# A change to a kernel

A Trainium2 kernel in Tile for eight cores. Each change is traced through the code before it is run; then its result is given, and at the end why.

## The inputs

From the reference program:

~~~python
kernel_name = 'mk_adj_resnorm_d2_adj_r2_73db6b'
~~~

The reference program's inputs, by name, type and shape, before any split over the cores:

~~~text
x: bfloat16 [8, 1024, 256]
adj: bfloat16 [1024, 1024]
L0_gnn_Wq: bfloat16 [256, 256]
L0_gnn_Wk: bfloat16 [256, 256]
L0_gnn_Wv: bfloat16 [256, 256]
L1_gnn_Wq: bfloat16 [256, 256]
L1_gnn_bq: bfloat16 [256]
L1_gnn_Wk: bfloat16 [256, 256]
L1_gnn_bk: bfloat16 [256]
L1_gnn_Wv: bfloat16 [256, 256]
L1_gnn_bv: bfloat16 [256]
L1_gnn_Wo: bfloat16 [256, 256]
L1_gnn_bo: bfloat16 [256]
~~~

## The kernel

This version passes the check below.

~~~python
import concourse.bass as bass
import concourse.tile as tile
from concourse import mybir
from concourse.libnrt import PhysicalAddress, get_dma_mask_from_physical, logical_to_physical_core_id
BF = mybir.dt.bfloat16
F32 = mybir.dt.float32
I32 = mybir.dt.int32
AF = mybir.ActivationFunctionType
ALU = mybir.AluOpType
EPS = 1e-5
SCALE = 1.0 / (32.0 ** 0.5)
N_EARLY = 36
LAG = 3
BUDGET = 48
POOL_FROM = 20
POOL_LAST = 56
def input_shard_spec():
    return {"x": (("core_a", "core_b", "hbm"), None, None)}
def kernel(tc, ins, outs):
    nc = tc.nc
    out = outs[0]
    x = ins["x"]
    adj = ins["adj"]
    outv = out.rearrange("r (t p) d -> p r t d", p=128)
    cp = tc.alloc_tile_pool(name="const", bufs=1)
    bp = tc.alloc_tile_pool(name="big", bufs=1)
    wp = tc.alloc_tile_pool(name="work", bufs=2)
    pp = tc.alloc_tile_pool(name="pbuf", bufs=46)
    psS = tc.alloc_tile_pool(name="psS", bufs=1, space=bass.MemoryType.PSUM)
    def rsqrt(dst, v, bias, n):
        lg = wp.tile([128, n], F32, name="lg")
        with tc.high_priority():
            nc.scalar.activation(out=lg[:], in_=v, func=AF.Ln, bias=bias)
            nc.scalar.activation(out=dst, in_=lg[:], func=AF.Exp, scale=-0.5)
    def layernorm(dst, r, n):
        st = wp.tile([128, n, 6], F32, name="bnst")
        mv = wp.tile([128, n, 2], F32, name="bnmv")
        rs = wp.tile([128, n], F32, name="rstd")
        for i in range(n):
            nc.vector.bn_stats(out=st[:, i, :], in_=r[i])
        for i in range(n):
            nc.vector.bn_aggr(out=mv[:, i, :], in_=st[:, i, :])
        rsqrt(rs[:], mv[:, :, 1], epsc[:, 0:1], n)
        for i in range(n):
            nc.vector.tensor_scalar(out=dst[i], in0=r[i], scalar1=mv[:, i, 0:1], scalar2=rs[:, i : i + 1],
                                    op0=ALU.subtract, op1=ALU.mult)
    x1 = bp.tile([128, 8, 256], BF, name="x1")
    x1b = bp.tile([128, 8, 256], BF, name="x1b")
    qT = bp.tile([128, 2, 1024], BF, name="qT")
    kT = bp.tile([128, 2, 1024], BF, name="kT")
    v33 = bp.tile([128, 8, 8, 33], BF, name="v33")
    adjT = bp.tile([128, 8, 1024], BF, name="adjT")
    erow = cp.tile([1, 1024], BF, name="erow")
    svr = cp.tile([1, 8, 33], BF, name="svr")
    ident = cp.tile([128, 128], BF, name="ident")
    ones = cp.tile([128, 1], BF, name="ones")
    bq = cp.tile([128, 2], BF, name="bq")
    bk = cp.tile([128, 2], BF, name="bk")
    bvb = cp.tile([128, 256], BF, name="bvb")
    bob = cp.tile([128, 256], BF, name="bob")
    def load_w(pool, name, eng):
        t = pool.tile([128, 2, 256], BF, name="w_" + name)
        eng.dma_start(out=t[:], in_=ins[name].rearrange("(c p) d -> p c d", p=128))
        return t
    sb0 = tc.alloc_tile_pool(name="l0", bufs=1)
    ps0 = tc.alloc_tile_pool(name="ps0", bufs=1, space=bass.MemoryType.PSUM)
    xn = sb0.tile([128, 8, 256], BF, name="xn")
    xr = x.rearrange("b (t p) d -> p (b t) d", p=128)
    adjn = sb0.tile([128, 8, 1024], BF, name="adjn")
    adjr = adj.rearrange("(t p) n -> p t n", p=128)
    wq0 = load_w(sb0, "L0_gnn_Wq", nc.sync)
    wk0 = load_w(sb0, "L0_gnn_Wk", nc.scalar)
    nc.sync.dma_start(out=xn[:, 0:4, :], in_=xr[:, 0:4, :])
    wv0 = load_w(sb0, "L0_gnn_Wv", nc.scalar)
    nc.scalar.dma_start(out=xn[:, 4:8, :], in_=xr[:, 4:8, :])
    nc.sync.dma_start(out=adjn[:, 0:4, 0:512], in_=adjr[:, 0:4, 0:512])
    nc.sync.dma_start(out=adjn[:, 4:8, 0:512], in_=adjr[:, 4:8, 0:512])
    pid = nc.gpsimd.partition_id()
    adjc = sb0.tile([128, 8, 128], BF, name="adjc")
    with nc.allow_non_contiguous_dma(reason="one column block"):
        nc.gpsimd.dma_start(out=adjc[:], in_=adjr[:, :, bass.ds(pid * 128, 128)])
    wk1 = load_w(cp, "L1_gnn_Wk", nc.sync)
    wq1 = load_w(cp, "L1_gnn_Wq", nc.sync)
    wv1 = load_w(cp, "L1_gnn_Wv", nc.sync)
    for i in range(2):
        ts = slice(4 * i, 4 * i + 4)
        nc.sync.dma_start(out=adjn[:, ts, 512:1024], in_=adjr[:, ts, 512:1024])
    wo1 = load_w(cp, "L1_gnn_Wo", nc.sync)
    junk = cp.tile([128, 512], BF, name="junk")
    nc.vector.memset(junk[:], 0.0)
    nc.gpsimd.memset(ident[:], 1.0)
    nc.gpsimd.affine_select(out=ident[:], in_=ident[:], compare_op=ALU.is_equal, fill=0.0, base=0,
                            pattern=[[-1, 128]], channel_multiplier=1)
    nc.gpsimd.memset(ones[:], 1.0)
    with nc.allow_non_contiguous_dma(reason="bias columns"):
        nc.gpsimd.dma_start(out=bq[:], in_=ins["L1_gnn_bq"].rearrange("(c p) -> p c", p=128))
        nc.gpsimd.dma_start(out=bk[:], in_=ins["L1_gnn_bk"].rearrange("(c p) -> p c", p=128))
    nc.gpsimd.dma_start(out=bvb[:], in_=ins["L1_gnn_bv"].rearrange("(o d) -> o d", o=1).to_broadcast([128, 256]))
    nc.gpsimd.dma_start(out=bob[:], in_=ins["L1_gnn_bo"].rearrange("(o d) -> o d", o=1).to_broadcast([128, 256]))
    nc.gpsimd.memset(v33[:], 1.0)
    bqf = cp.tile([128, 2], F32, name="bqf")
    nc.gpsimd.tensor_copy(out=bqf[:], in_=bq[:])
    warm = cp.tile([128, 1], BF, name="warm")
    nc.scalar.preload_act_table_set("natural_log_exp_and_others")
    nc.scalar.activation(out=warm[:], in_=junk[:, 0:1], func=AF.Exp)
    epsc = cp.tile([128, 2], F32, name="epsc")
    nc.vector.memset(epsc[:, 0:1], EPS)
    nc.vector.memset(epsc[:, 1:2], 0.0)
    def mtile(shape, dt=F32):
        return ps0.tile(shape, dt, name="M", bufs=3)
    jp = psS.tile([128, 2, 512], F32, name="S0")
    for i in range(8):
        nc.tensor.matmul(jp[:, 0, :], lhsT=junk[:, 0:128], rhs=junk[:], start=True, stop=True)
    vcopy = nc.vector.tensor_copy
    acopy = nc.scalar.copy
    xT = sb0.tile([128, 2, 1024], BF, name="xT")
    def emit_xT(h, cpy):
        pt = mtile([128, 2, 512], BF)
        for t in range(4):
            for c in range(2):
                nc.tensor.transpose(pt[:, c, t * 128 : t * 128 + 128], xn[:, h * 4 + t, c * 128 : c * 128 + 128], ident[:])
        for c in range(2):
            cpy[c](out=xT[:, c, h * 512 : h * 512 + 512], in_=pt[:, c, :])
    mps = mtile([128, 2, 256])
    for c in range(2):
        for e in range(2):
            nc.tensor.matmul(mps[:, c, :], lhsT=wq0[:, e, c * 128 : c * 128 + 128], rhs=wk0[:, e, :],
                             start=(e == 0), stop=(e == 1))
    msb = sb0.tile([128, 2, 256], BF, name="msb")
    acopy(out=msb[:], in_=mps[:])
    emit_xT(0, [vcopy, vcopy])
    yT = sb0.tile([128, 2, 1024], BF, name="yT")
    v0 = sb0.tile([128, 8, 256], BF, name="v0")
    wv0T = sb0.tile([128, 2, 256], BF, name="wv0T")
    def emit_y(j, cpy):
        for dc in range(2):
            yp = mtile([128, 512])
            for c in range(2):
                nc.tensor.matmul(yp[:], lhsT=msb[:, c, dc * 128 : dc * 128 + 128],
                                 rhs=xT[:, c, j * 512 : j * 512 + 512], start=(c == 0), stop=(c == 1))
            cpy[dc](out=yT[:, dc, j * 512 : j * 512 + 512], in_=yp[:])
    def emit_wv0T():
        wvp = mtile([128, 2, 256], BF)
        for c in range(2):
            for e in range(2):
                nc.tensor.transpose(wvp[:, c, e * 128 : e * 128 + 128], wv0[:, e, c * 128 : c * 128 + 128], ident[:])
        vcopy(out=wv0T[:], in_=wvp[:])
    def emit_v0(mps_, cpy):
        for mp in mps_:
            vp = mtile([128, 2, 256])
            for i in range(2):
                mt = mp * 2 + i
                for c in range(2):
                    nc.tensor.matmul(vp[:, i, :], lhsT=xT[:, c, mt * 128 : mt * 128 + 128], rhs=wv0T[:, c, :],
                                     start=(c == 0), stop=(c == 1))
            cpy(out=v0[:, mp * 2 : mp * 2 + 2, :], in_=vp[:])
    def exchange_adjT():
        ap_ = mtile([128, 1024], BF)
        for t in range(8):
            nc.tensor.transpose(ap_[:, t * 128 : t * 128 + 128], adjc[:, t, :], ident[:])
        am = sb0.tile([128, 1024], BF, name="am")
        vcopy(out=am[:], in_=ap_[:])
        with tc.collective(replica_groups=[list(range(8))], shared_outs=[adjT[:]], sems=1) as ca:
            inc = ca.remote_dma_broadcast_einops(adjT[:], am[:], remote_sem=ca.sems[0], repeat="R p f -> S p R f")
            ca.wait_inc(ca.sems[0], inc, acquire=[adjT[:]])
    grp = {}
    def rel_stage(g, after_rel=None, sq_act=False):
        js = slice(g * 256, g * 256 + 256)
        AT = sb0.tile([128, 8, 256], BF, name="AT", bufs=2)
        SQ = sb0.tile([128, 8, 256], BF, name="SQ", bufs=2)
        for b in range(4):
            R = mtile([128, 2, 256])
            for i in range(2):
                mt = b * 2 + i
                for c in range(2):
                    nc.tensor.matmul(R[:, i, :], lhsT=xT[:, c, mt * 128 : mt * 128 + 128], rhs=yT[:, c, js],
                                     start=(c == 0), stop=(c == 1))
            ms = slice(b * 2, b * 2 + 2)
            nc.vector.tensor_tensor(out=AT[:, ms, :], in0=R[:], in1=adjn[:, ms, js], op=ALU.mult)
            if sq_act:
                nc.scalar.activation(out=SQ[:, ms, :], in_=AT[:, ms, :], func=AF.Square)
            else:
                nc.gpsimd.tensor_tensor(out=SQ[:, ms, :], in0=AT[:, ms, :], in1=AT[:, ms, :], op=ALU.mult)
            if after_rel is not None:
                after_rel(b)
        grp[g] = (AT, SQ)
    def value_stage(g):
        AT, SQ = grp[g]
        ot = ps0.tile([128, 2, 256], F32, name="O", bufs=1)
        for i in range(2):
            for mt in range(8):
                nc.tensor.matmul(ot[:, i, :], lhsT=AT[:, mt, i * 128 : i * 128 + 128], rhs=v0[:, mt, :],
                                 start=(mt == 0), stop=(mt == 7))
        ssp = mtile([128, 2])
        for i in range(2):
            for mt in range(8):
                nc.tensor.matmul(ssp[:, i : i + 1], lhsT=SQ[:, mt, i * 128 : i * 128 + 128], rhs=ones[:],
                                 start=(mt == 0), stop=(mt == 7))
        rn = wp.tile([128, 2], F32, name="rn")
        rsqrt(rn[:], ssp[:], epsc[:, 1:2], 2)
        grp[g] = (ot, rn)
    def norm_stage(g):
        ot, rn = grp[g]
        r = wp.tile([128, 2, 256], F32, name="r")
        for i in range(2):
            nc.vector.scalar_tensor_tensor(out=r[:, i, :], in0=ot[:, i, :], scalar=rn[:, i : i + 1],
                                           in1=xn[:, 2 * g + i, :], op0=ALU.mult, op1=ALU.add)
        layernorm([x1[:, 2 * g + i, :] for i in range(2)], [r[:, i, :] for i in range(2)], 2)
    def qkv_stage(g, act_kq):
        cs = slice(g * 256, g * 256 + 256)
        pt = mtile([128, 2, 256], BF)
        for t in range(2):
            for c in range(2):
                nc.tensor.transpose(pt[:, c, t * 128 : t * 128 + 128], x1[:, 2 * g + t, c * 128 : c * 128 + 128], ident[:])
        x1T = wp.tile([128, 2, 256], BF, name="x1T")
        (acopy if act_kq else vcopy)(out=x1T[:], in_=pt[:])
        for (dst, w, b) in ((kT, wk1, bk), (qT, wq1, bq)):
            kp = mtile([128, 2, 256])
            for dc in range(2):
                for c in range(2):
                    nc.tensor.matmul(kp[:, dc, :], lhsT=w[:, c, dc * 128 : dc * 128 + 128], rhs=x1T[:, c, :],
                                     start=(c == 0), stop=(c == 1))
            if act_kq and b is bq:
                for dc in range(2):
                    nc.scalar.activation(out=dst[:, dc, cs], in_=kp[:, dc, :], func=AF.Identity, bias=bqf[:, dc : dc + 1])
            else:
                nc.vector.tensor_tensor(out=dst[:, :, cs], in0=kp[:], in1=b[:].unsqueeze(2).to_broadcast([128, 2, 256]), op=ALU.add)
        vp = mtile([128, 2, 256])
        for i in range(2):
            for c in range(2):
                nc.tensor.matmul(vp[:, i, :], lhsT=x1T[:, c, i * 128 : i * 128 + 128], rhs=wv1[:, c, :],
                                 start=(c == 0), stop=(c == 1))
        for i in range(2):
            nc.vector.tensor_tensor(out=v33[:, 2 * g + i, :, 0:32], in0=vp[:, i, :].rearrange("p (h d) -> p h d", h=8),
                                    in1=bvb[:].rearrange("p (h d) -> p h d", h=8), op=ALU.add)
        for i in range(2):
            nc.gpsimd.tensor_tensor(out=x1b[:, 2 * g + i, :], in0=x1[:, 2 * g + i, :], in1=bob[:], op=ALU.add)
    def emit_empty():
        dg = mtile([128, 8])
        for qt in range(8):
            for kt in range(8):
                nc.tensor.matmul(dg[:, qt : qt + 1], lhsT=adjT[:, kt, qt * 128 : qt * 128 + 128], rhs=ones[:],
                                 start=(kt == 0), stop=(kt == 7))
        ecol = wp.tile([128, 8], BF, name="ecol")
        nc.vector.tensor_scalar(out=ecol[:], in0=dg[:], scalar1=0.0, scalar2=None, op0=ALU.is_equal)
        for h in range(2):
            ep = mtile([1, 512])
            for i in range(4):
                nc.tensor.matmul(ep[:, i * 128 : i * 128 + 128], lhsT=ecol[:, h * 4 + i : h * 4 + i + 1], rhs=ident[:],
                                 start=True, stop=True)
            nc.vector.tensor_copy(out=erow[:, h * 512 : h * 512 + 512], in_=ep[:])
    def keep_warm(n):
        for _ in range(n):
            jt = mtile([128, 512])
            for i in range(4):
                nc.tensor.matmul(jt[:], lhsT=junk[:, 0:128],
                                 rhs=v33[:, 4:6, :, :].rearrange("p k h d -> p (k h d)")[:, 0:512], start=True, stop=True)
    emit_y(0, [vcopy, acopy])
    emit_wv0T()
    emit_xT(1, [vcopy, acopy])
    emit_v0([0, 1], acopy)
    def during_first(b):
        if b >= 2:
            emit_v0([b], acopy)
    items = []
    for i in range(3):
        for c in range(i):
            items.append(((2 * c, 2 * c + 1), (2 * i, 2 * i + 1)))
        for p in range(i + 1):
            items.append(((2 * i, 2 * i + 1), (2 * p, 2 * p + 1)))
    for c in range(3):
        items.append(((2 * c, 2 * c + 1), (6, 7)))
    for t in (6, 7):
        for p in range(2):
            items.append(((t,), tuple(range(4 * p, 4 * p + 4))))
    state = dict(slot=0)
    pm = {}
    pools = {}
    masks = []
    def s_tile():
        n = state["slot"]
        state["slot"] += 1
        if n < N_EARLY:
            return psS.tile([128, 2, 512], F32, name=f"S{n % 2}")
        k = (n - N_EARLY) % 3
        return (psS if k < 2 else pools["psC"]).tile([128, 2, 512], F32, name=f"S{k}")
    def emit_pair(qts, kts, g):
        nq, nk = len(qts), len(kts)
        q0 = qts[0] * 128
        qw = nq * 128
        S = [s_tile() for _ in range(2)]
        if state["slot"] > N_EARLY:
            nc.tensor.matmul(S[0][:, 0, :], lhsT=junk[:, 0:128], rhs=junk[:], start=True, stop=True)
        for kk, kt in enumerate(kts):
            for hl in range(4):
                p0 = 32 * hl
                nc.tensor.matmul(S[hl // 2][:, hl % 2, kk * qw : kk * qw + qw],
                                 lhsT=kT[p0 : p0 + 32, g, kt * 128 : kt * 128 + 128],
                                 rhs=qT[p0 : p0 + 32, g, q0 : q0 + qw], start=True, stop=True, tile_position=(p0, 0))
        mask = adjT[:, kts[0] : kts[0] + nk, q0 : q0 + qw].unsqueeze(1).to_broadcast([128, 2, nk, qw])
        for hp in range(2):
            P = pp.tile([128, 2, nk, qw], BF, name="P")
            nc.scalar.activation(out=P[:].rearrange("p i k q -> p i (k q)"), in_=S[hp][:], func=AF.Exp, scale=SCALE)
            masks.append((P, mask, state["slot"] - 1 + hp))
            for t, qt in enumerate(qts):
                for kk, kt in enumerate(kts):
                    for i in range(2):
                        pm[qt, kt, g * 4 + hp * 2 + i] = P[:, i, kk, t * 128 : t * 128 + 128]
    def emit_masks(left):
        while len(masks) > left:
            P, mk, n = masks.pop(0)
            eng = nc.gpsimd if n % 2 == 0 and POOL_FROM < n < POOL_LAST else nc.vector
            eng.tensor_tensor(out=P[:], in0=P[:], in1=mk, op=ALU.mult)
    def emit_items(n):
        for _ in range(n):
            qts, kts = items.pop(0)
            for g in range(2):
                emit_pair(qts, kts, g)
    rel_stage(0, during_first, sq_act=True)
    value_stage(0)
    emit_y(1, [acopy, acopy])
    norm_stage(0)
    rel_stage(1)
    qkv_stage(0, True)
    value_stage(1)
    emit_items(1)
    exchange_adjT()
    norm_stage(1)
    rel_stage(2)
    qkv_stage(1, True)
    value_stage(2)
    emit_items(3)
    norm_stage(2)
    rel_stage(3)
    qkv_stage(2, False)
    value_stage(3)
    norm_stage(3)
    emit_items(3)
    qkv_stage(3, False)
    emit_items(2)
    emit_empty()
    keep_warm(6)
    svp = mtile([1, 264])
    for kt in range(8):
        nc.tensor.matmul(svp[:], lhsT=ones[:], rhs=v33[:, kt, :, :].rearrange("p h d -> p (h d)"), start=(kt == 0), stop=(kt == 7))
    nc.vector.tensor_copy(out=svr[:].rearrange("p h d -> p (h d)"), in_=svp[:])
    ps0.release()
    sb0.release()
    psC = tc.alloc_tile_pool(name="psC", bufs=1, space=bass.MemoryType.PSUM, reuse_waits="tile")
    pools["psC"] = psC
    sbC = tc.alloc_tile_pool(name="att", bufs=1, reuse_waits="tile")
    sends = [(0, 1), (2, 3), (4, 5), (6,), (7,)]
    every = {ts: sbC.tile([128, 8, len(ts), 256], BF, name=f"every{ts[0]}") for ts in sends}
    mine = {ts: sbC.tile([128, len(ts), 256], BF, name=f"mine{ts[0]}") for ts in sends}
    with tc.collective(replica_groups=[list(range(8))], shared_outs=[e[:] for e in every.values()], sems=5) as cc:
        avs = {}
        attns = {}
        def av_part(qt, kts):
            if qt not in avs:
                avs[qt] = av = psC.tile([128, 8, 33], F32, name=f"av{qt % 2}")
                nc.tensor.matmul(av[:].rearrange("p h d -> p (h d)"), lhsT=erow[:, qt * 128 : qt * 128 + 128],
                                 rhs=svr[:].rearrange("p h d -> p (h d)"), start=True, stop=False, skip_group_check=True)
            for kt in kts:
                for h in range(8):
                    nc.tensor.matmul(avs[qt][:, h, :], lhsT=pm[qt, kt, h], rhs=v33[:, kt, h, :], start=False,
                                     stop=(kt == 7), skip_group_check=True)
        def av_norm(qt):
            av = avs[qt]
            attns[qt] = attn = wp.tile([128, 8, 32], BF, name="attn")
            rd = wp.tile([128, 8, 1], F32, name="rd")
            with tc.high_priority():
                nc.vector.reciprocal(out=rd[:], in_=av[:, :, 32:33])
                nc.vector.tensor_tensor(out=attn[:], in0=av[:, :, 0:32], in1=rd[:].to_broadcast([128, 8, 32]), op=ALU.mult)
        def turn(qt):
            F = psC.tile([128, 512], F32, name=f"av{qt % 2}")
            aps = F[:, 0:128].bitcast(BF)
            for g in range(2):
                nc.tensor.transpose(aps[:, g * 128 : g * 128 + 128],
                                    attns[qt][:, 4 * g : 4 * g + 4, :].rearrange("p h d -> p (h d)"), ident[:])
            aT = wp.tile([128, 2, 128], BF, name="aT")
            with tc.high_priority():
                nc.vector.tensor_copy(out=aT[:].rearrange("p g q -> p (g q)"), in_=aps)
            avs[qt] = (F, aT)
        def project(qt):
            F, aT = avs[qt]
            w = F[:, 256:512]
            for g in range(2):
                nc.tensor.matmul(w, lhsT=aT[:, g, :], rhs=wo1[:, g, :], start=(g == 0), stop=(g == 1))
            ts = next(ts for ts in sends if qt in ts)
            r = wp.tile([128, 256], F32, name="r1", bufs=3)
            with tc.high_priority():
                nc.vector.tensor_tensor(out=r[:], in0=w, in1=x1b[:, qt, :], op=ALU.add)
            layernorm([mine[ts][:, qt - ts[0], :]], [r[:]], 1)
            if qt == ts[-1]:
                send(ts)
        owed = []
        def send(ts):
            k = sends.index(ts)
            last = k == len(sends) - 1
            owed.append(k)
            due = list(owed) if last else owed[:-1]
            for arm in tc.SwitchCoreId([mybir.EngineType.Pool]):
                rank = arm.logical % 8
                phys = logical_to_physical_core_id(arm.logical - rank, arm.node_id_4, trn_type="TRN2")
                to = PhysicalAddress.from_phys(phys, node_id=arm.node_id_4)
                t = cc.remote_dma(every[ts][:, rank, :, :].rearrange("p t d -> p (t d)"),
                                  mine[ts][:].rearrange("p t d -> p (t d)"), remote_sem=cc.sems[k],
                                  pid=to.pnc, routing_id=to.rid,
                                  dma_engine_mask=get_dma_mask_from_physical(int(arm) % 128, phys))
                if rank == 0:
                    for d in due:
                        ds = sends[d]
                        cc.wait_inc(cc.sems[d], got(d, arm), acquire=[every[ds][:]])
                        for n, qt in enumerate(ds):
                            nc.gpsimd.dma_start(out=outv[:, :, qt, :], in_=every[ds][:, :, n, :])
            del owed[: len(due)]
        def got(d, arm):
            base = arm.logical - arm.logical % 8
            ph = [logical_to_physical_core_id(base + r, arm.node_id_4, trn_type="TRN2") for r in range(8)]
            return sum(bin(get_dma_mask_from_physical(p, ph[0])).count("1") for p in ph)
        steps = [(it, g) for it in items for g in range(2)]
        bg = []
        for qt in range(8):
            parts = []
            for n, ((qts, kts), g) in enumerate(steps):
                if qt in qts and g == 1:
                    parts.append((n + LAG, kts))
            late = {kt for _, kts in parts for kt in kts}
            early = [kt for kt in range(8) if kt not in late]
            if early:
                parts = [(0, early[a : a + 2]) for a in range(0, len(early), 2)] + parts
            for ready, kts in parts:
                for a in range(0, len(kts), 2):
                    bg.append((ready, 16, lambda qt=qt, ks=kts[a : a + 2]: av_part(qt, ks)))
            bg.append((0, 0, lambda qt=qt: av_norm(qt)))
            bg.append((0, 6, lambda qt=qt: turn(qt)))
            bg.append((0, 16, lambda qt=qt: project(qt)))
        with tc.manual_schedule(engines={mybir.EngineType.PE}):
            order = []
            groups = []
            g_ = []
            for e in bg:
                g_.append(e)
                if e[1] == 16 and len(g_) >= 3 and g_[-2][1] == 6:
                    groups.append(g_)
                    g_ = []
            held = []
            for grp_ in groups:
                av, (nm, tn, pj) = grp_[:-3], grp_[-3:]
                for n, e in enumerate(av):
                    order.append(e)
                    if held and n < 2:
                        order.append(held.pop(0))
                order.extend(held)
                order.append(nm)
                held = [tn, pj]
            order.extend(held)
            for n, ((qts, kts), g) in enumerate(steps):
                emit_pair(qts, kts, g)
                emit_masks(2)
                budget = BUDGET
                while order and order[0][0] <= n and budget > 0:
                    budget -= order[0][1]
                    order.pop(0)[2]()
            emit_masks(0)
            while order:
                order.pop(0)[2]()
    for pool in (sbC, psC, psS, pp, wp, bp, cp):
        pool.release()
~~~

## The check

Each version is built for the chip and then run in the instruction-level simulator with its race detector on. The run must end, and the outputs must be finite and agree with the reference within bounds. A version can fail by a data race, a semaphore race, a deadlock, NaN or inf, wrong values, a read of memory that it has not written, or a refusal by the build. The simulator fills memory that was never written with NaN and refuses most reads of bytes that still belong to an earlier tile. Tile gives a tile its slot at its first write; tiles of one tag take their slots in the order in which the code first writes them, while other ready work may be reordered; a deadlock over slots is found when the kernel is built.

## Change 1, to the kernel above

~~~diff
--- before.py
+++ after.py
@@ -12,7 +12,7 @@
 N_EARLY = 36
 LAG = 3
 BUDGET = 48
-POOL_FROM = 20
+POOL_FROM = 32
 POOL_LAST = 56
 def input_shard_spec():
     return {"x": (("core_a", "core_b", "hbm"), None, None)}
@@ -32,7 +32,22 @@
         with tc.high_priority():
             nc.scalar.activation(out=lg[:], in_=v, func=AF.Ln, bias=bias)
             nc.scalar.activation(out=dst, in_=lg[:], func=AF.Exp, scale=-0.5)
-    def layernorm(dst, r, n):
+    def rsqrt_pool(dst, v, n):
+        eng = nc.gpsimd
+        a = wp.tile([128, n], F32, name="nr_a")
+        y = wp.tile([128, n], F32, name="nr_y")
+        t = wp.tile([128, n], F32, name="nr_t")
+        eng.tensor_scalar(out=a[:], in0=v, scalar1=EPS, scalar2=None, op0=ALU.add)
+        eng.tensor_scalar(out=t[:].bitcast(I32), in0=a[:].bitcast(I32), scalar1=1, scalar2=None,
+                          op0=ALU.logical_shift_right)
+        eng.tensor_scalar(out=y[:].bitcast(I32), in0=t[:].bitcast(I32), scalar1=-1.0, scalar2=1597463007.0,
+                          op0=ALU.mult, op1=ALU.add)
+        for it in range(2):
+            eng.tensor_tensor(out=t[:], in0=y[:], in1=y[:], op=ALU.mult)
+            eng.tensor_tensor(out=t[:], in0=t[:], in1=a[:], op=ALU.mult)
+            eng.tensor_scalar(out=t[:], in0=t[:], scalar1=-0.5, scalar2=1.5, op0=ALU.mult, op1=ALU.add)
+            eng.tensor_tensor(out=(dst if it == 1 else y[:]), in0=t[:], in1=y[:], op=ALU.mult)
+    def layernorm(dst, r, n, pool=False):
         st = wp.tile([128, n, 6], F32, name="bnst")
         mv = wp.tile([128, n, 2], F32, name="bnmv")
         rs = wp.tile([128, n], F32, name="rstd")
@@ -40,7 +55,11 @@
             nc.vector.bn_stats(out=st[:, i, :], in_=r[i])
         for i in range(n):
             nc.vector.bn_aggr(out=mv[:, i, :], in_=st[:, i, :])
-        rsqrt(rs[:], mv[:, :, 1], epsc[:, 0:1], n)
+        if pool:
+            with tc.high_priority():
+                rsqrt_pool(rs[:], mv[:, :, 1], n)
+        else:
+            rsqrt(rs[:], mv[:, :, 1], epsc[:, 0:1], n)
         for i in range(n):
             nc.vector.tensor_scalar(out=dst[i], in0=r[i], scalar1=mv[:, i, 0:1], scalar2=rs[:, i : i + 1],
                                     op0=ALU.subtract, op1=ALU.mult)
@@ -205,7 +224,7 @@
         for i in range(2):
             nc.vector.scalar_tensor_tensor(out=r[:, i, :], in0=ot[:, i, :], scalar=rn[:, i : i + 1],
                                            in1=xn[:, 2 * g + i, :], op0=ALU.mult, op1=ALU.add)
-        layernorm([x1[:, 2 * g + i, :] for i in range(2)], [r[:, i, :] for i in range(2)], 2)
+        layernorm([x1[:, 2 * g + i, :] for i in range(2)], [r[:, i, :] for i in range(2)], 2, pool=(g >= 2))
     def qkv_stage(g, act_kq):
         cs = slice(g * 256, g * 256 + 256)
         pt = mtile([128, 2, 256], BF)
@@ -250,11 +269,9 @@
                                  start=True, stop=True)
             nc.vector.tensor_copy(out=erow[:, h * 512 : h * 512 + 512], in_=ep[:])
     def keep_warm(n):
+        jt = ps0.tile([128, 512], F32, name="O", bufs=1)
         for _ in range(n):
-            jt = mtile([128, 512])
-            for i in range(4):
-                nc.tensor.matmul(jt[:], lhsT=junk[:, 0:128],
-                                 rhs=v33[:, 4:6, :, :].rearrange("p k h d -> p (k h d)")[:, 0:512], start=True, stop=True)
+            nc.tensor.matmul(jt[:], lhsT=junk[:, 0:128], rhs=junk[:], start=True, stop=True)
     emit_y(0, [vcopy, acopy])
     emit_wv0T()
     emit_xT(1, [vcopy, acopy])
@@ -334,12 +351,12 @@
     rel_stage(3)
     qkv_stage(2, False)
     value_stage(3)
+    emit_empty()
     norm_stage(3)
     emit_items(3)
+    keep_warm(14)
     qkv_stage(3, False)
     emit_items(2)
-    emit_empty()
-    keep_warm(6)
     svp = mtile([1, 264])
     for kt in range(8):
         nc.tensor.matmul(svp[:], lhsT=ones[:], rhs=v33[:, kt, :, :].rearrange("p h d -> p (h d)"), start=(kt == 0), stop=(kt == 7))
~~~

### Trace

1. Hunks in order.
 - `POOL_FROM` goes from 20 to 32: it selects the engine for some mask multiplies on the `P` tiles.
 - New `rsqrt_pool`: GpSimd work on `wp` tags `nr_a`, `nr_y`, `nr_t`, each [128, n] F32, with I32 bitcasts.
 - `layernorm` gains `pool`, which replaces the `rsqrt` call that writes `rs`.
 - `norm_stage` passes `pool=(g >= 2)`.
 - `keep_warm` takes one `ps0` tile of tag "O" in place of "M" tiles, and its rhs becomes `junk`.
 - `emit_empty()` moves from after `emit_items(2)` to before `norm_stage(3)`. `keep_warm(14)` moves to before `qkv_stage(3, False)`.

2. `POOL_FROM`. The engine is GpSimd when `n % 2 == 0 and POOL_FROM < n < POOL_LAST`. Before, the even n from 22 to 54 were chosen; now 34 to 54. So n = 22, 24, 26, 28, 30 and 32 move to VectorE.
 - Operands: `P` is SBUF BF and the mask is a view of `adjT`, also SBUF. Both start at partition 0, so the differing-quadrant condition for VectorE does not arise.
 - Does a reader overtake a mask? `emit_pair` appends the mask, `emit_masks(2)` leaves two, and `av_part` entries carry `n + LAG` with LAG 3. At the first step (n = 0), 36 + 2 entries are queued and 36 are emitted before any `order` entry runs. The early `pm` entries belong to n up to 35, so all are masked. The code order of mask and reader is the same for either engine.

3. Slots of `pp`. There are 16 items × 2 g × 2 hp = 64 `P` tiles over 46 slots. Tile 46 needs tile 0 released by its `av_part` matmuls, whose order is fixed on the PE. A mask moved to VectorE waits only for its own exp and for `adjT`. It adds no edge from a later `P` to an earlier one, so there is no slot cycle.

4. `rsqrt_pool`, legality. `v` is `mv[:, :, 1]`, an SBUF F32 view [128, 2] of step 2 elements. `a`, `y`, `t` and `rs` are SBUF. No operand lies in PSUM, which GpSimd cannot reach according to the Trainium skill's PSUM page. Dtypes are four bytes on both sides of each bitcast. The shift has int32 input and output with scalar 1. The Trainium skill does not say which ALU ops GpSimd `tensor_scalar` accepts; nothing printed marks this one as refused.

5. Its values. Take v + EPS = 1.0, bits 1065353216.
 - The shift gives 532676608.
 - Times -1.0 plus 1597463007.0 gives about 1064786399. If this is done in fp32, a number near 2^30 is spaced 64 apart, so the integer is off by at most some tens of units. That is around 1e-5 relative in the mantissa.
 - The float is about 0.966, 3.4 % low.
 - Trip 0: t = 0.933, then 1.5 − 0.467 = 1.033, y = 0.998.
 - Trip 1: the residual falls to a few 1e-6 and goes to `dst`, because `it == 1`.
 The result stays below 2^31, so the int32 write does not overflow. Accuracy is far finer than the BF output of `x1`.

6. Its first writes. `a` is written before the shift reads it, `t` by the shift before the multiply-add, and `y` by that before trip 0. Every column is covered (n = 2), and `rs` is written in full in trip 1. Does GpSimd's in-place chain read stale bytes? Each instruction covers the same partitions, so each core reads its own 16 partitions, and Tile generates the semaphores for each read-after-write. `high_priority` changes the order among ready work, not the dependencies.

7. Space, since the total is close. Bytes per partition:
 - `bp`: 5 buffers of 4096, 4096, 4096, 4096, 4224, plus `adjT` 16384 = 36992.
 - `cp`: 2048 + 544 + 256 + 96 + 1024 (`bvb`, `bob`) + 4096 (four weights) + 1024 (`junk`) + 96 = 9184.
 - `wp`: 2 × 4352 + 3 × 1024 = 11776.
 - `pp`: 46 × 2048 = 94208.
 - `sb0`: 58368.
 Sum 210528. The new tags add 3 × 2 × 32 = 192, giving 210720 against about 208 KiB. It fits by about 2,100. After `sb0` is released, `sbC` needs 32768 + 4096, less than 58368.

8. `keep_warm`. Tag "O" has held [128, 2, 256] F32 = 2048 bytes, and `jt` is [128, 512] F32 = 2048 bytes: one bank. The banks stay at S0 2 + S1 2 + M 3 + O 1 = 8.
 Does `jt` wait for ever? With bufs=1 its first write needs `ot` of g = 3 released. The last readers of that `ot` are the two `scalar_tensor_tensor` calls in `norm_stage(3)`, emitted before `keep_warm(14)`. They need `rn`, which needs `ssp`, from earlier PE work. No later PE instruction is needed, so the wait ends.
 The 14 matmuls overwrite one bank on one engine, where the Trainium skill says matmuls start and complete in program order. `jt` has no reader; its release follows its writers and precedes the reuse of the bank by `psC`. `junk` is zeroed at the start.

9. `emit_empty` moved. It reads `adjT`, `ones`, `ident`. `exchange_adjT()` stands much earlier, and `wait_inc(..., acquire=[adjT[:]])` orders the receipt before these matmuls. Is there a cycle between cores? The broadcast's data come from `adjc`, transposes and a copy, all emitted before.
 Tiles: `dg` and two `ep` take M slots; earlier M holders are `ssp` (read by ScalarE) and qkv tiles, all with readers already emitted. `dg` groups run one column after another, so a later start clears bits of finished groups only. `erow` is written whole in two halves before `av_part` reads it.

10. Neighbours. `qkv_stage(3)` still follows `norm_stage(3)`; `svp` still follows all writes to `v33`. The removed `keep_warm` reads of `v33` carried no wait another consumer relied upon, since `svp` has its own dependencies. GpSimd's chains for g = 2 and 3 sit beside the SQ multiplies and the adjT wait; all of these need only earlier work.

11. Weighing. No access lacks an order, no slot wait closes a cycle, and space and banks fit. The riskiest new access is the GpSimd integer chain through the bitcasts, closed by the full writes in `rsqrt_pool` and its two Newton trips; builder acceptance of the shift is the remaining uncertainty. The forecast is that the version passes.

Verdict before the run: it passes the check (chance of passing: 85 in 100).

### Result

The version was refused by the build.

~~~text
AssertionError: tensor_scalar on nc.gpsimd: op0=logical_shift_right and op1=bypass must each be one of bypass, add, subtract, mult, max, min, is_equal, is_gt, is_ge, is_le, is_lt, the Pool engine's TENSOR_SCALAR op set (neuron-cc: NCC_IXCG966 "Instruction engine check failed (Pool)"; a bit-vector op pair is a Vector-engine-only form there, NCC_IBIR766). not_equal and the bit-vector ops run on nc.vector.tensor_scalar; divide, pow, mod and abs_max on neither engine's tensor_scalar
~~~

## Trying a fix

The message refuses a `tensor_scalar` on `nc.gpsimd` whose `op0` is `logical_shift_right`, with `op1` defaulting to bypass; only the first is outside the listed Pool set. The change brought it in with the second instruction of `rsqrt_pool`, which halves the bits of `a` into `t`. It is the only shift in the file. The other GpSimd `tensor_scalar` calls use add and mult, both listed. A repair can supply the seed 1597463007 - bits/2 from listed ops. Since the next instruction already multiplies the bits and adds the constant, taking `a` with -0.5 instead of `t` with -1.0 yields the same seed up to rounding and needs no shift. Moving the shift to VectorE would also do, but would split the chain that the change keeps on GpSimd.

~~~diff
--- before.py
+++ after.py
@@ -39,7 +39,5 @@
         t = wp.tile([128, n], F32, name="nr_t")
         eng.tensor_scalar(out=a[:], in0=v, scalar1=EPS, scalar2=None, op0=ALU.add)
-        eng.tensor_scalar(out=t[:].bitcast(I32), in0=a[:].bitcast(I32), scalar1=1, scalar2=None,
-                          op0=ALU.logical_shift_right)
-        eng.tensor_scalar(out=y[:].bitcast(I32), in0=t[:].bitcast(I32), scalar1=-1.0, scalar2=1597463007.0,
+        eng.tensor_scalar(out=y[:].bitcast(I32), in0=a[:].bitcast(I32), scalar1=-0.5, scalar2=1597463007.0,
                           op0=ALU.mult, op1=ALU.add)
         for it in range(2):
~~~

The remaining GpSimd scalar instructions use only mult and add. For 1.0 the seed is still about 1064786399, within tens of units of fp32 rounding, and two Newton trips absorb that. `t` is now first written in trip 0, before any read. The new risk is the fractional factor on an int32 operand, which needs the fp32 elementwise path. A fault hidden in the moved `emit_empty` or `keep_warm` looks unlikely, as slots and banks were recounted. Chance of passing: 86 in 100.

The patched version passed the check.

The pass confirms that the shift was what the build refused, and that the `mult`/`add` pair on the int32 view gives values within the bounds. The patch cures the fault and keeps the change whole, with the chain still on GpSimd. It gives up only the shift's exact halving of the bits. Moving the shift to `nc.vector`, where the message allows it, was not tried, and the patched version was not run on a chip.

## Why change 1 failed

The deciding rule comes from the build's message: on the Pool engine both ops of a `tensor_scalar` must come from a short set of arithmetic ops and comparisons, and bit-vector ops run on VectorE. Before the change nothing tested these lines against it: `layernorm` called `rsqrt`, two ScalarE activations, and the kernel issued no `tensor_scalar` on GpSimd at all.

On a chip. The build refuses this version, so no program exists and nothing reaches a chip.

The trace in hindsight. Step 4 went wrong. It reached the right instruction, but closed with "nothing printed marks this one as refused". That closes a step on the absence of a rule. Step 11 then called acceptance of the shift the remaining uncertainty, yet forecast a pass at 85.

The printed code showed where to doubt: in the passing kernel, GpSimd compute uses `tensor_tensor` with mult or add, `tensor_copy`, `memset` and `affine_select`, never a shift. `op0=ALU.logical_shift_right` beside `eng = nc.gpsimd` was thus a new op on that engine, with nothing in support.

The counts of steps 2 and 3 hold, but for one label. `items` holds 3 + 6 + 3 + 4 = 16 entries, each with 2 g and 2 hp, so step 3's 64 `P` tiles is right. Step 2's "n up to 35" is one short: `state["slot"] - 1 + hp` numbers the early masks 1 to 36. All 36 are emitted before any `order` entry runs, so the conclusion there stands.

Step 5's doubt about fp32 rounding near 2^30 applies to the patched version as well, which also forms its seed by a multiply and an add; that version's values passed.

To carry over. When a change moves arithmetic onto GpSimd, check each `op0` and `op1` of its `tensor_scalar` calls against the Pool op set that the message lists; a shift or other bit-vector op is not in it.
